# A change to a kernel

A Trainium2 kernel in raw Bass. Each change is traced through the code before it is run; then its result is given, and at the end why.

## The inputs

The reference program's inputs, by name, type and shape:

~~~text
x: float32 [8, 128, 256]
ctx_2048: float32 [8, 128, 256]
L0_attn_Wq: float32 [2048, 256]
L0_attn_Wk: float32 [512, 256]
L0_attn_Wv: float32 [512, 256]
L0_attn_Wo: float32 [256, 2048]
L0_xattn_ssm_kernel: float32 [16, 256]
L0_xattn_D: float32 [16]
L0_ffn_W_gate: float32 [16, 256]
L0_ffn_W_qkv: float32 [768, 256]
~~~

## The kernel

This version passes the check below. Parts that the changes do not touch are left out, as marked.

~~~python
import concourse.bass as bass
from concourse import mybir
from contextlib import ExitStack
FP32 = mybir.dt.float32
BF16 = mybir.dt.bfloat16
FP32R = mybir.dt.float32r
ALU = mybir.AluOpType
ACT = mybir.ActivationFunctionType
AX = mybir.AxisListType
P = 128
NB = 8
D = 256
C = D // P
NG = 4
HG = 4
NH = NG * HG
NS = 2
BH = NB // NS
TOK = BH * P
UNITS = NG * NS
XH = 16
HD = 8
NPAIR = HD * (HD + 1) // 2
PAIR_AT = [sum(HD - e for e in range(d)) for d in range(HD)]
FH = 16
FD = 16
FB = P // FD
FC = 4
CW = FC * FD
EPS = 1e-5
CONV = 4
COLS = ["K", "Q0", "Q1", "Q2", "Q3", "V"]
FRONT = ["K", "Q0", "Q1", "Q2", "Q3", "V", "C0"]
BODY = ["K", "Q0", "Q1", "Q2", "Q3", "C1", "C2", "C3", "C0", "V"]
LAST = ["C1", "C2", "C3"]
ROPED = ["K", "Q0", "Q1", "Q2", "Q3"]
def decoder_kernel(nc, xt_d, x_d, wqkv_d, wo_d, toep_d, dcoef_d, ctx_d, wf_d, cos_d, sin_d, ident_d,
                   anti_d, causal_d, blocks_d, ties_d, out_d):
    ctx = ExitStack()
    with ctx:
        def sb(name, shape, dt=FP32):
            return ctx.enter_context(nc.sbuf_tensor(name, shape, dt))
        def sem(name):
            return ctx.enter_context(nc.semaphore(name))
# ... lines 45 to 48 left out
        w_raw = sb("w_raw", [P, C, 6 * P])
# ... lines 50 to 80 left out
        head_hi = sb("head_hi", [P, 2, HG * P], FP32R)
        head_lo = sb("head_lo", [P, 2, HG * P], FP32R)
        stats = sb("stats", [P, BH, 6])
        mean_var1 = sb("mean_var1", [P, NB, 2])
        rstd1 = sb("rstd1", [P, NB])
        stats_of = [sb(f"stats{n}", [P, 6]) for n in (2, 3)]
        mean_var_of = [sb(f"mean_var{n}", [P, 2]) for n in (2, 3)]
        var_eps1 = sb("var_eps1", [P, NB])
        var_eps_of = [sb(f"var_eps{n}", [P, 1]) for n in (2, 3)]
        rstd_of = [sb(f"rstd{n}", [P, 1]) for n in (2, 3)]
        half_pow = sb("half_pow", [P, BH])
        carrier = sb("carrier", [P, 1])
        prod = q_rope[:, :, :, :].rearrange("p n h t -> p n (h t)").rearrange(
            "p n (a j i) -> p n a j i", j=HD, i=HD)
        kblock = x_hi[:, :, :, :].rearrange("p j n (h k) -> p j n h k", k=P)
        wf = sb("wf", [P, C, 3 * D + FH])
        qmix = rot[:, :, 0:D]
        mixT = t_cos[:, :, 0:D]
        x1 = v_tok[:, :, 0:D]
        x2 = v_tok[:, :, D:2 * D]
        x2T = k_rope[:, :, 0:D]
        qf = w_hi[:, :, 0:FC * P].rearrange("p j (c t) -> p j c t", t=P)
        gate = sb("gate", [P, FH])
        gexp = sb("gexp", [P, FH])
        gtop = sb("gtop", [P, 1])
        gneg = sb("gneg", [P, 1])
        gsum = sb("gsum", [P, 1])
        gprob = sb("gprob", [P, 1])
        gscore = sb("gscore", [P, FH])
        gbest = sb("gbest", [P, 1])
        chosen = sb("chosen", [P, FH])
        kv_masked = x_raw[:, 0, :].rearrange("p (n h d) -> p n h d", n=2, h=FH)
        kv_shared = sb("kv_shared", [P, 2, FD])
        krep = x_raw[:, 1, 0:P].rearrange("p (h d) -> p h d", d=FD)
        ksT = x_raw[:, 1, P:2 * P]
        ksT_hi = sb("ksT_hi", [P, P], FP32R)
        ksT_lo = sb("ksT_lo", [P, P], FP32R)
        vext = sb("vext", [P, NB, FD + 1])
        yden = sb("yden", [P, FH])
        ynorm = x_raw[:, 1, 2 * P:4 * P].rearrange("p (h d) -> p h d", d=FD)
        bank = [ctx.enter_context(nc.psum_tensor(f"bank{i}", [P, 512], FP32)) for i in range(8)]
        proj_bank = [bank[0], bank[1]]
        score_bank = [bank[2], bank[3]]
        probT_bank, headT_bank = bank[4], bank[5]
        acc_bank = [bank[6], bank[7]]
        front_bank = dict(zip(FRONT, [bank[0], bank[1], bank[6], bank[7], bank[4], bank[0], bank[1]]))
        fscore_bank = [bank[4], bank[5]]
        fprobT_bank = [bank[2], bank[3]]
        mix_bank, tf_bank, kvf_bank, y_bank = bank[0], bank[1], bank[6], bank[7]
        in_xt = sem("in_xt")
        x_hi_done = sem("x_hi_done")
        x_lo_done = sem("x_lo_done")
        w_hi_done = sem("w_hi_done")
        w_lo_done = sem("w_lo_done")
        wo_hi_done = sem("wo_hi_done")
        wo_lo_done = sem("wo_lo_done")
        in_w_first = sem("in_w_first")
        in_w = sem("in_w")
        in_wo = sem("in_wo")
        in_trig = sem("in_trig")
        in_ident = sem("in_ident")
        in_toep = [sem("in_toep0"), sem("in_toep1")]
        in_skip = sem("in_skip")
        in_ctx = sem("in_ctx")
        in_x = sem("in_x")
        in_ffn = sem("in_ffn")
        mask_done = sem("mask_done")
        const_set = sem("const_set")
        toep_done = sem("toep_done")
        proj_done = sem("proj_done")
        rot_done = sem("rot_done")
        cos_done = sem("cos_done")
        sin_done = sem("sin_done")
        rope_done = sem("rope_done")
        vT_done = sem("vT_done")
        v_turned = sem("v_turned")
        v_done = sem("v_done")
        conv_done = sem("conv_done")
        kv_done = sem("kv_done")
        scores_done = sem("scores_done")
        max_done = sem("max_done")
        exp_done = sem("exp_done")
        rden_done = sem("rden_done")
        norm_done = sem("norm_done")
        pt_done = sem("pt_done")
        ptcopy_done = sem("ptcopy_done")
        pv_done = sem("pv_done")
        head_hi_done = sem("head_hi_done")
        head_lo_done = sem("head_lo_done")
        wo_done = sem("wo_done")
        acc_done = sem("acc_done")
        ln1 = [sem(f"ln1_{n}") for n in ("stats", "aggr", "eps", "rstd", "out")]
        ln2 = [sem(f"ln2_{n}") for n in ("sum", "stats", "aggr", "eps", "rstd", "out")]
        ln3 = [sem(f"ln3_{n}") for n in ("sum", "stats", "aggr", "eps", "rstd", "out")]
        x1T_done = sem("x1T_done")
        qmix_done = sem("qmix_done")
        prod_done = sem("prod_done")
        near_done = sem("near_done")
        mixT_done = sem("mixT_done")
        mix_done = sem("mix_done")
        x2T_done = sem("x2T_done")
        x2_kept = sem("x2_kept")
        x2copy_done = sem("x2copy_done")
        gate_mm_done = sem("gate_mm_done")
        gate_done = sem("gate_done")
        kvf_done = sem("kvf_done")
        qT_done = sem("qT_done")
        qf_hi_done = sem("qf_hi_done")
        qf_lo_done = sem("qf_lo_done")
        gtop_done = sem("gtop_done")
        gneg_done = sem("gneg_done")
        gexp_done = sem("gexp_done")
        gprob_done = sem("gprob_done")
        gscore_done = sem("gscore_done")
        gbest_done = sem("gbest_done")
        chosen_done = sem("chosen_done")
        masked_done = sem("masked_done")
        shared_done = sem("shared_done")
        krep_done = sem("krep_done")
        vext_done = sem("vext_done")
        ksT_done = sem("ksT_done")
        kscopy_done = sem("kscopy_done")
        ks_lo_done = sem("ks_lo_done")
        kblock_lo_done = sem("kblock_lo_done")
        kblock_hi_done = sem("kblock_hi_done")
        fscores_done = sem("fscores_done")
        fmax_done = sem("fmax_done")
        fexp_done = sem("fexp_done")
        fpt_done = sem("fpt_done")
        fptcopy_done = sem("fptcopy_done")
        y_done = sem("y_done")
        yden_done = sem("yden_done")
        ynorm_done = sem("ynorm_done")
        stored = sem("stored")
        def proj_count(u, i):
            return len(FRONT) + len(BODY) * u + i + 1
        def item_bank(i):
            return proj_bank[(len(FRONT) + i) % 2]
        def rope_count(u_next, name):
            return len(ROPED) * u_next + ROPED.index(name) + 1
        def rope_parity(j_next, name):
            return (len(ROPED) * j_next + ROPED.index(name)) % 2
        def two_back(eng, done, n, k):
            if k >= 2:
                eng.wait_ge(done, 4 * n + k - 1)
        def at_least(eng, done, n, back):
            if not (isinstance(n, int) and n < back):
                eng.wait_ge(done, n - back + 1)
        block = ctx.enter_context(nc.Block())
        def phase_a(eng, unit):
            with eng.Fori(0, NG - 1, 1) as v:
                unit(v, 0, True, True)
                unit(v, 1, True, True)
            unit(NG - 1, 0, True, False)
            unit(NG - 1, 1, False, False)
        def phase_b(eng, seq, last_seq):
            with eng.Fori(0, NB // 2 - 2, 1) as w:
                seq(2 * w, 0)
                seq(2 * w + 1, 1)
            for b in range(NB - 4, NB):
                last_seq(b, b % 2)
        NEAR, FAR = range(0, HD // 2), range(HD // 2, HD)
        def pair_products(eng, b, j, distances):
            q = qmix[:, j, :].rearrange("p (a i) -> p a i", i=HD)
            pr = prod[:, j, :, :, :].rearrange("p a j i -> p a (j i)")
            y = y36[:, b, :, :, :].rearrange("p c h n -> p (c h) n")
            for d in distances:
                at, n = PAIR_AT[d], HD - d
                last = eng.tensor_tensor(pr[:, :, d * HD:d * HD + (n - 1) * (HD + 1) + 1:HD + 1],
                                         y[:, :, at:at + n], q[:, :, 0:n], ALU.mult)
                if d:
                    last = eng.tensor_tensor(pr[:, :, d:d + (n - 1) * (HD + 1) + 1:HD + 1],
                                             y[:, :, at:at + n], q[:, :, d:HD], ALU.mult)
            return last
        @block.sync
        def _(sp):
            def load_toep(u, j):
                if not (isinstance(u, int) and u <= 1):
                    sp.wait_ge(proj_done, proj_count(u - 2, BODY.index("C3")))
                sp.dma_start(toep[:, j, :, :], toep_d[:, bass.ds(2 * u, 2), :]).then_inc(in_toep[j], 16)
            sp.dma_start(x_raw[:, :, :], xt_d[:, 0, :, :]).then_inc(in_xt, 16)
            sp.dma_start(cos[:, :], cos_d).then_inc(in_trig, 16)
            sp.dma_start(sin[:, :], sin_d).then_inc(in_trig, 16)
            sp.dma_start(ctxT[:, :, :, :], ctx_d).then_inc(in_ctx, 16)
            load_toep(0, 0)
            sp.dma_start(dcoef[:, :], dcoef_d).then_inc(in_skip, 16)
            sp.dma_start(anti[:, :], anti_d).then_inc(in_skip, 16)
            sp.dma_start(ident[:, :], ident_d).then_inc(in_ident, 16)
            sp.wait_ge(x_lo_done, 1)
            sp.dma_start(x_raw[:, :, :], xt_d[:, 1, :, :]).then_inc(in_xt, 16)
            sp.dma_start(wo_raw[:, :, :], wo_d[:, 0:HG, :]).then_inc(in_wo, 16)
            load_toep(1, 1)
            sp.dma_start(x[:, :, :], x_d).then_inc(in_x, 16)
            with sp.Fori(0, NG - 1, 1) as v:
                sp.wait_ge(w_lo_done, 2 * v + 2)
                sp.dma_start(w_raw[:, :, :], wqkv_d[:, v + 1, :, :]).then_inc(in_w, 16)
                sp.wait_ge(wo_lo_done, v + 1)
                sp.dma_start(wo_raw[:, :, :], wo_d[:, bass.ds(HG * v + HG, HG), :]).then_inc(in_wo, 16)
                load_toep(2 * v + 2, 0)
                load_toep(2 * v + 3, 1)
            sp.dma_start(wf[:, :, :], wf_d).then_inc(in_ffn, 16)
            sp.dma_start(causal_raw[:, :], causal_d).then_inc(in_ffn, 16)
            sp.dma_start(blocks[:, :], blocks_d).then_inc(in_ffn, 16)
            sp.dma_start(ties[:, :], ties_d).then_inc(in_ffn, 16)
            with sp.Fori(0, NB, 1) as b:
                sp.wait_ge(ln3[5], b + 1)
                sp.dma_start(out_d[b, :, :], x[:, b, :]).then_inc(stored, 16)
            sp.wait_ge(stored, 16 * NB)
        @block.tensor
        def _(pe):
            def project(j, name, out, first=False):
                col = COLS.index(name) * P
                for n, (wp, xp) in enumerate(((w_hi, x_hi), (w_hi, x_lo), (w_lo, x_hi))):
                    if first and n == 1:
                        pe.wait_ge(x_lo_done, 1)
                    if first and n == 2:
                        pe.wait_ge(w_lo_done, 1)
                    for c in range(C):
                        last = pe.matmul(out[:, :], wp[:, c, col:col + P], xp[:, j, c, :],
                                         start=(c + n == 0), stop=(c == C - 1 and n == 2))
                last.then_inc(proj_done, 1)
            def v_turn(u_next, out):
                pe.wait_ge(vT_done, u_next + 1)
                for b in range(BH):
                    last = pe.transpose(out[:, b * P:(b + 1) * P], vT[:, b * P:(b + 1) * P], ident[:, :])
                last.then_inc(v_turned, 1)
            def conv(j, i, bank_out):
                hh, lb = i // 2, i % 2
                out = bank_out[:, 0:NB * NPAIR]
                for m in range(lb + 1):
                    tap = (lb - m) * P
                    last = pe.matmul(out, toep[:, j, hh, tap:tap + P],
                                     kv[:, j, m, hh * NB:(hh + 1) * NB, :],
                                     start=(m == 0), stop=(m == lb))
                last.then_inc(proj_done, 1)
            def scores(u, j, k):
                if k == 0:
                    pe.wait_ge(rope_done, len(ROPED) * (u + 1))
                if isinstance(u, int) and 4 * u + k < 2:
                    pass
                else:
                    pe.wait_ge(exp_done, 4 * u + k - 1)
                for h in range(HG):
                    last = pe.matmul(score_bank[k % 2][:, h * P:(h + 1) * P],
                                     q_rope[:, j, h, k * P:(k + 1) * P],
                                     k_rope[:, j, k * P:(k + 1) * P], start=True, stop=True)
                last.then_inc(scores_done, 1)
            pe.wait_ge(x_hi_done, 1)
            pe.wait_ge(w_hi_done, 1)
            for name in COLS:
                if name == "V":
                    pe.wait_ge(cos_done, 1)
                if name == "Q2":
                    pe.wait_ge(w_lo_done, 2)
                project(0, name, front_bank[name], first=(name == "K"))
            scores(0, 0, 0)
            pe.wait_ge(in_ident, 16)
            v_turn(0, front_bank["V"])
            scores(0, 0, 1)
            pe.wait_ge(cos_done, 2)
            pe.wait_ge(kv_done, 1)
            pe.wait_ge(toep_done, 1)
            conv(0, 0, front_bank["C0"])
            def bank_free(u, items, i):
                if i >= 2:
                    name, un = items[i - 2], u + 1
                else:
                    name, un = BODY[len(BODY) - 2 + i], u
                if name == "V":
                    pe.wait_ge(v_done, un + 1)
                elif name == "C0":
                    pe.wait_ge(conv_done, CONV * un + 1)
                elif name[0] == "C":
                    pe.wait_ge(conv_done, CONV * u + int(name[1]) + 1)
                else:
                    pe.wait_ge(cos_done, rope_count(un, name))
            def unit(v, j, has_next, has_more):
                u = 2 * v + j
                items = BODY if has_next else LAST
                def item(name):
                    if name not in items:
                        return
                    i = items.index(name)
                    bank_free(u, items, i)
                    if name == "C0":
                        pe.wait_ge(kv_done, u + 2)
                        pe.wait_ge(toep_done, u + 2)
                        conv(1 - j, 0, item_bank(i))
                    elif name[0] == "C":
                        conv(j, int(name[1]), item_bank(i))
                    else:
                        if name == "K" and j == 0:
                            pe.wait_ge(x_lo_done, 2)
                        if name in ("K", "Q2") and j == 1:
                            pe.wait_ge(w_lo_done, 2 * v + (3 if name == "K" else 4))
                        project(1 - j, name, item_bank(i))
                def turn(k):
                    t = 4 * u + k
                    pe.wait_ge(norm_done, t + 1)
                    if k:
                        pe.wait_ge(ptcopy_done, t)
                    for h in range(HG):
                        last = pe.transpose(probT_bank[:, h * P:(h + 1) * P],
                                            prob[:, k % 2, h * P:(h + 1) * P], ident[:, :])
                    last.then_inc(pt_done, 1)
                def values(k):
                    t = 4 * u + k
                    if k == 0:
                        pe.wait_ge(v_done, u + 1)
                    pe.wait_ge(ptcopy_done, t + 1)
                    if k:
                        pe.wait_ge(head_lo_done, t)
                    pe.matmul(headT_bank[:, :], v_tok[:, j, k * P:(k + 1) * P], probT[:, k % 2, :],
                              start=True, stop=True).then_inc(pv_done, 1)
                def output(k):
                    t = 4 * u + k
                    if k == 0:
                        pe.wait_ge(wo_lo_done, v + 1)
                    pe.wait_ge(head_lo_done, t + 1)
                    for h in range(HG):
                        for n, (hp, wp) in enumerate(((head_hi, wo_hi), (head_hi, wo_lo),
                                                      (head_lo, wo_hi))):
                            last = pe.matmul(acc_bank[k // 2][:, (k % 2) * D:(k % 2 + 1) * D],
                                             hp[:, k % 2, h * P:(h + 1) * P], wp[:, 4 * v + h, :],
                                             start=(h + n == 0), stop=(h == HG - 1 and n == 2))
                    last.then_inc(wo_done, 1)
                if not has_next:
                    item("C1")
                    turn(0)
                    item("C2")
                    item("C3")
                    scores(u, j, 2)
                    values(0)
                    turn(1)
                    scores(u, j, 3)
                    pe.wait_ge(conv_done, CONV * UNITS)
                    x1_turn(0, 0)
                    output(0)
                    values(1)
                    turn(2)
                    x1_turn(1, 1)
                    output(1)
                    values(2)
                    turn(3)
                    mix_turn(0, 0)
                    output(2)
                    values(3)
                    pe.wait_ge(in_ffn, 64)
                    x2_turn(0, 0)
                    gate_project(0, 0)
                    x1_turn(2, 0)
                    output(3)
                    return
                item("K")
                turn(0)
# ... lines 436 to 460 left out
            def x1_turn(b, j):
                pe.wait_ge(ln1[4], b + 1)
                if isinstance(b, int) and b == 1:
                    pe.wait_ge(qmix_done, 1)
                else:
# ... lines 466 to 469 left out
                last.then_inc(x1T_done, 1)
            def mix_turn(b, j):
                pe.wait_ge(mixT_done, b + 1)
                pe.wait_ge(qmix_done, NB if isinstance(b, int) and b == NB - 1 else b + 2)
                for c in range(C):
                    last = pe.transpose(mix_bank[:, c * P:(c + 1) * P], mixT[:, j, c * P:(c + 1) * P],
                                        ident[:, :])
                last.then_inc(mix_done, 1)
            def x2_turn(b, j):
                pe.wait_ge(ln2[5], b + 1)
                for c in range(C):
                    last = pe.transpose(mix_bank[:, c * P:(c + 1) * P], x2[:, j, c * P:(c + 1) * P],
                                        ident[:, :])
                last.then_inc(x2T_done, 1)
            def gate_project(b, j):
                pe.wait_ge(x2copy_done, b + 1)
                at_least(pe, qf_lo_done, b, 1)
                for c in range(C):
                    last = pe.matmul(tf_bank[:, D:D + FH], x2T[:, j, c * P:(c + 1) * P],
                                     wf[:, c, 3 * D:3 * D + FH], start=(c == 0), stop=(c == C - 1))
                last.then_inc(gate_mm_done, 1)
            def kv_project(b, j, c):
                if c == 0:
                    at_least(pe, masked_done, b, 1)
                last = pe.matmul(kvf_bank[:, :], x2T[:, j, c * P:(c + 1) * P], wf[:, c, D:3 * D],
                                 start=(c == 0), stop=(c == C - 1))
                if c == C - 1:
                    last.then_inc(kvf_done, 1)
            def query_project(b, j):
                if isinstance(b, int) and b == 0:
                    pe.wait_ge(gate_done, 1)
                else:
                    pe.wait_ge(kscopy_done, b + 1)
                for n in range(C):
                    for c in range(C):
                        last = pe.matmul(tf_bank[:, n * P:(n + 1) * P], wf[:, c, n * P:(n + 1) * P],
                                         x2T[:, j, c * P:(c + 1) * P], start=(c == 0), stop=(c == C - 1))
                last.then_inc(qT_done, 1)
            def key_turn(b):
                pe.wait_ge(krep_done, b + 1)
                if isinstance(b, int) and b == 0:
                    pe.wait_ge(qf_lo_done, 1)
                pe.transpose(tf_bank[:, 0:P], krep[:, :, :].rearrange("p n d -> p (n d)"),
                             ident[:, :]).then_inc(ksT_done, 1)
            def fscores(b, j, c):
                if c == 0:
                    pe.wait_ge(kblock_hi_done, b + 1)
                    pe.wait_ge(kblock_lo_done, b + 1)
                    pe.wait_ge(qf_lo_done, b + 1)
                out = fscore_bank[c % 2]
                own = slice(CW * (c % 2), CW * (c % 2 + 1))
                pe.matmul(out[:, :], qf[:, j, c, :], kblock[:, j, 0, :, :], start=True, stop=False)
                pe.matmul(out[:, :], qf[own, j, c, :], kblock[own, j, 1, :, :], start=False, stop=False)
                pe.matmul(out[:, :].rearrange("p (h k) -> p h k", k=P), identb[:, :],
                          causal[:, :].unsqueeze(1).to_broadcast([P, 4, P]),
                          start=False, stop=True).then_inc(fscores_done, 1)
            def fturn(b, c):
                pe.wait_ge(fexp_done, 4 * b + c + 1)
                for h in range(4):
                    last = pe.transpose(fprobT_bank[c % 2][:, h * P:(h + 1) * P],
                                        prob[:, c % 2, h * P:(h + 1) * P], ident[:, :])
                last.then_inc(fpt_done, 1)
            def fvalues(b, c):
                pe.wait_ge(fptcopy_done, 4 * b + c + 1)
                if c == 0:
                    pe.wait_ge(vext_done, b + 1)
                    at_least(pe, ynorm_done, b, 1)
                for h in range(4):
                    f = 4 * c + h
                    last = pe.matmul(y_bank[:, f * (FD + 1):(f + 1) * (FD + 1)],
                                     probT[:, c % 2, h * P:(h + 1) * P], vext[:, b, :],
                                     start=True, stop=True)
                last.then_inc(y_done, 1)
            phase_a(pe, unit)
            pe.wait_ge(acc_done, 2 * UNITS - 1)
            kv_project(0, 0, 0)
            kv_project(0, 0, 1)
            query_project(0, 0)
            mix_turn(1, 1)
            key_turn(0)
            x2_turn(1, 1)
            x1_turn(3, 1)
            gate_project(1, 1)
            pe.wait_ge(mask_done, 1)
            pe.wait_ge(acc_done, 2 * UNITS)
            fscores(0, 0, 0)
            fscores(0, 0, 1)
            kv_project(1, 1, 0)
            kv_project(1, 1, 1)
            fturn(0, 0)
            mix_turn(2, 0)
            fscores(0, 0, 2)
            key_turn(1)
            def seq(b, j):
                query_project(b + 1, 1 - j)
                fturn(b, 1)
                fscores(b, j, 3)
                x2_turn(b + 2, j)
                fvalues(b, 0)
                fturn(b, 2)
                x1_turn(b + 4, j)
                fvalues(b, 1)
                fscores(b + 1, 1 - j, 0)
                gate_project(b + 2, j)
                kv_project(b + 2, j, 0)
                kv_project(b + 2, j, 1)
                fvalues(b, 2)
                fturn(b, 3)
                fscores(b + 1, 1 - j, 1)
                mix_turn(b + 3, 1 - j)
                fturn(b + 1, 0)
                key_turn(b + 2)
                fvalues(b, 3)
                fscores(b + 1, 1 - j, 2)
            def last_seq(b, j):
                if b + 1 < NB:
                    query_project(b + 1, 1 - j)
                fturn(b, 1)
                fscores(b, j, 3)
                if b + 2 < NB:
                    x2_turn(b + 2, j)
                fvalues(b, 0)
                fturn(b, 2)
                if b + 1 < NB:
                    fscores(b + 1, 1 - j, 0)
                if b + 2 < NB:
                    gate_project(b + 2, j)
                fvalues(b, 1)
                fturn(b, 3)
                if b + 1 < NB:
                    fscores(b + 1, 1 - j, 1)
                if b + 2 < NB:
                    kv_project(b + 2, j, 0)
                    kv_project(b + 2, j, 1)
                fvalues(b, 2)
                if b + 3 < NB:
                    mix_turn(b + 3, 1 - j)
                if b + 1 < NB:
                    fturn(b + 1, 0)
                if b + 2 < NB:
                    key_turn(b + 2)
                if b + 1 < NB:
                    fscores(b + 1, 1 - j, 2)
                fvalues(b, 3)
            phase_b(pe, seq, last_seq)
        @block.scalar
        def _(act):
            act.dma_start(w_raw[:, :, 0:3 * P], wqkv_d[:, 0, :, 0:3 * P]).then_inc(in_w_first, 16)
            act.dma_start(w_raw[:, :, 3 * P:], wqkv_d[:, 0, :, 3 * P:]).then_inc(in_w, 16)
            def split_w(g, part, uses):
                if isinstance(g, int) and part == 0:
                    act.wait_ge(in_w_first, 16)
                elif isinstance(g, int) or part == 0:
                    act.wait_ge(in_w, 16 * g + 16)
                if uses is not None:
                    act.wait_ge(proj_done, uses)
                cols = slice(part * 3 * P, (part + 1) * 3 * P)
                act.copy(w_hi[:, :, cols], w_raw[:, :, cols]).then_inc(w_hi_done, 1)
            def split_wo(g):
                act.wait_ge(in_wo, 16 * g + 16)
                act.copy(wo_hi[:, bass.ds(HG * g, HG), :], wo_raw[:, :, :]).then_inc(wo_hi_done, 1)
            act.wait_ge(in_xt, 16)
            act.copy(x_hi[:, 0, :, :], x_raw[:, :, :]).then_inc(x_hi_done, 1)
            split_w(0, 0, None)
            split_w(0, 1, None)
            def rotate(u_next, j_next, name, bank_in, count):
                r, par = rope_count(u_next, name), rope_parity(j_next, name)
                act.wait_ge(proj_done, count)
                if not (isinstance(r, int) and r <= 2):
                    act.wait_ge(sin_done, r - 2)
                H2 = P // 2
                act.copy(rot[0:H2, par, :], bank_in[H2:P, :])
                act.copy(rot[H2:P, par, :], bank_in[0:H2, :]).then_inc(rot_done, 1)
            def copy_vT(bank_in, count):
                act.wait_ge(proj_done, count)
                act.copy(vT[:, :], bank_in[:, :]).then_inc(vT_done, 1)
            def copy_v(u_next, j_next, bank_in):
                act.wait_ge(v_turned, u_next + 1)
                act.copy(v_tok[:, j_next, :], bank_in[:, :]).then_inc(v_done, 1)
            def conv_copy(j, i, h, bank_in, count):
                act.wait_ge(proj_done, count)
                act.copy(y36[:, :, i % 2, h, :],
                         bank_in[:, 0:NB * NPAIR].rearrange("p (b n) -> p b n", b=NB)
                         ).then_inc(conv_done, 1)
            def exps(u, k):
                t = 4 * u + k
                act.wait_ge(max_done, t + 1)
                if not (isinstance(t, int) and t < 2):
                    act.wait_ge(pt_done, t - 1)
                for h in range(HG):
                    last = act.activation(prob[:, k % 2, h * P:(h + 1) * P],
                                          score_bank[k % 2][:, h * P:(h + 1) * P], ACT.Exp,
                                          bias=neg_max[:, k % 2, h:h + 1],
                                          accum_out=den[:, k % 2, h:h + 1])
                last.then_inc(exp_done, 1)
            for n, name in enumerate(ROPED):
                rotate(0, 0, name, front_bank[name], n + 1)
            act.wait_ge(in_xt, 32)
            act.copy(x_hi[:, 1, :, :], x_raw[:, :, :]).then_inc(x_hi_done, 1)
            copy_vT(front_bank["V"], FRONT.index("V") + 1)
            copy_v(0, 0, front_bank["V"])
            exps(0, 0)
            conv_copy(0, 0, 0, front_bank["C0"], FRONT.index("C0") + 1)
            split_wo(0)
            exps(0, 1)
            def unit(v, j, has_next, has_more):
                u = 2 * v + j
                items = BODY if has_next else LAST
                def item(name):
                    if name not in items:
                        return
                    at = items.index(name)
                    if name == "V":
                        copy_vT(item_bank(at), proj_count(u, at))
                    elif name == "C0":
                        conv_copy(1 - j, 0, 4 * v + 2 * j + 2, item_bank(at), proj_count(u, at))
                    elif name[0] == "C":
                        i = int(name[1])
                        conv_copy(j, i, 4 * v + 2 * j + i // 2, item_bank(at), proj_count(u, at))
                    else:
                        rotate(u + 1, j + 1, name, item_bank(at), proj_count(u, at))
                def head_copy(k):
                    t = 4 * u + k
                    act.wait_ge(pv_done, t + 1)
                    two_back(act, wo_done, u, k)
                    act.copy(head_hi[:, k % 2, :], headT_bank[:, :]).then_inc(head_hi_done, 1)
                if not has_next:
                    item("C1")
                    item("C2")
                    item("C3")
                    head_copy(0)
                    exps(u, 2)
                    mix_query(0, 0)
                    exps(u, 3)
                    head_copy(1)
                    mix_query(1, 1)
                    head_copy(2)
                    head_copy(3)
                    return
                item("K")
                item("Q0")
                head_copy(0)
                item("Q1")
                exps(u, 2)
                item("Q2")
                item("Q3")
                head_copy(1)
                item("C1")
                exps(u, 3)
                item("C2")
                if j == 0 and has_more:
                    split_w(v + 1, 0, proj_count(u, BODY.index("Q1")))
                item("C3")
                head_copy(2)
                exps(u + 1, 0)
                item("C0")
                if j == 1:
                    split_wo(v + 1)
                head_copy(3)
                item("V")
                if j == 0 and has_more:
                    split_w(v + 1, 1, proj_count(u, BODY.index("V")))
                copy_v(u + 1, 1 - j, item_bank(BODY.index("V")))
                exps(u + 1, 1)
            def mix_query(b, j):
                act.wait_ge(x1T_done, b + 1)
                at_least(act, prod_done, b, 2)
                act.copy(qmix[:, j, :], mix_bank[:, 0:D]).then_inc(qmix_done, 1)
            def x2_copy(b, j):
                act.wait_ge(x2T_done, b + 1)
                act.copy(x2T[:, j, :], mix_bank[:, 0:D]).then_inc(x2copy_done, 1)
            def keep_x2(b, j):
                act.wait_ge(ln2[5], b + 1)
                act.copy(x[:, b, :], x2[:, j, :]).then_inc(x2_kept, 1)
            def gate_copy(b):
                act.wait_ge(gate_mm_done, b + 1)
                at_least(act, chosen_done, b, 1)
                act.copy(gate[:, :], tf_bank[:, D:D + FH]).then_inc(gate_done, 1)
            def query_hi(b, j):
                act.wait_ge(qT_done, b + 1)
                queries = tf_bank[:, 0:D].rearrange("p (n t) -> p n t", t=P)
                for r in range(2):
                    own = slice(CW * r, CW * (r + 1))
                    last = act.mul(qf[own, j, r::2, :], queries[own, :, :], FD ** -0.5)
                last.then_inc(qf_hi_done, 1)
            def gate_exp(b):
                act.wait_ge(gneg_done, b + 1)
                at_least(act, gprob_done, b, 1)
                act.activation(gexp[:, :], gate[:, :], ACT.Exp, bias=gneg[:, 0:1],
                               accum_out=gsum[:, 0:1]).then_inc(gexp_done, 1)
            def key_copy(b):
                act.wait_ge(ksT_done, b + 1)
                at_least(act, kblock_lo_done, b, 1)
                act.copy(ksT[:, :], tf_bank[:, 0:P])
                act.copy(ksT_hi[:, :], tf_bank[:, 0:P]).then_inc(kscopy_done, 1)
            def block_keys_hi(b, j):
                if isinstance(b, int) and b == 0:
                    act.wait_ge(in_ffn, 64)
                act.wait_ge(kscopy_done, b + 1)
                for c in range(FC):
                    last = act.activation(kblock[:, j, 0, c, :], ksT_hi[:, :].bitcast(FP32), ACT.Copy,
                                          scale=blocks[:, c:c + 1])
                last.then_inc(kblock_hi_done, 1)
            def fexps(b, c):
                act.wait_ge(fmax_done, 4 * b + c + 1)
                for h in range(4):
                    last = act.activation(prob[:, c % 2, h * P:(h + 1) * P],
                                          fscore_bank[c % 2][:, h * P:(h + 1) * P], ACT.Exp,
                                          bias=neg_max[:, c % 2, h:h + 1])
                last.then_inc(fexp_done, 1)
            def fprob_copy(b, c):
                act.wait_ge(fpt_done, 4 * b + c + 1)
                act.copy(probT[:, c % 2, :], fprobT_bank[c % 2][:, :]).then_inc(fptcopy_done, 1)
# ... lines 783 to 800 left out
            block_keys_hi(1, 1)
            def seq(b, j):
                query_hi(b + 1, 1 - j)
                fexps(b, 2)
                fprob_copy(b, 1)
                x2_copy(b + 2, j)
                mix_query(b + 4, j)
                keep_x2(b + 2, j)
                fexps(b, 3)
                fprob_copy(b, 2)
                gate_copy(b + 2)
                fexps(b + 1, 0)
                gate_exp(b + 2)
                fprob_copy(b, 3)
                fexps(b + 1, 1)
                key_copy(b + 2)
                fprob_copy(b + 1, 0)
                block_keys_hi(b + 2, j)
            def last_seq(b, j):
                if b + 1 < NB:
                    query_hi(b + 1, 1 - j)
                fexps(b, 2)
                fprob_copy(b, 1)
                if b + 2 < NB:
                    x2_copy(b + 2, j)
                fexps(b, 3)
                fprob_copy(b, 2)
                if b + 2 < NB:
                    gate_copy(b + 2)
                if b + 1 < NB:
                    fexps(b + 1, 0)
                if b + 2 < NB:
                    gate_exp(b + 2)
                    keep_x2(b + 2, j)
                fprob_copy(b, 3)
                if b + 1 < NB:
                    fexps(b + 1, 1)
                if b + 2 < NB:
                    key_copy(b + 2)
                if b + 1 < NB:
                    fprob_copy(b + 1, 0)
                if b + 2 < NB:
                    block_keys_hi(b + 2, j)
            phase_b(act, seq, last_seq)
        @block.vector
        def _(dve):
            def take_cos(u_next, j_next, name, bank_in):
                r, par = rope_count(u_next, name), rope_parity(j_next, name)
                dve.wait_ge(rot_done, r)
                if not (isinstance(r, int) and r <= 2):
                    dve.wait_ge(rope_done, r - 2)
                dve.tensor_tensor(t_cos[:, par, :].rearrange("p (b t) -> p b t", b=BH),
                                  bank_in[:, :].rearrange("p (b t) -> p b t", b=BH),
                                  cos[:, :].unsqueeze(1).to_broadcast([P, BH, P]),
                                  ALU.mult).then_inc(cos_done, 1)
            def add_sin(u_next, j_next, name):
# ... lines 857 to 859 left out
                else:
                    dst = q_rope[:, j_next % 2, int(name[1]), :]
                dve.wait_ge(cos_done, r)
                dve.wait_ge(sin_done, r)
# ... lines 864 to 867 left out
            def split_lo(lo, raw, hi, hi_ready, count, done):
                dve.wait_ge(hi_ready, count)
                dve.tensor_tensor(lo, raw, hi.bitcast(FP32), ALU.subtract).then_inc(done, 1)
            def split_w(g, part):
                cols = slice(part * 3 * P, (part + 1) * 3 * P)
                split_lo(w_lo[:, :, cols], w_raw[:, :, cols], w_hi[:, :, cols], w_hi_done,
                         2 * g + part + 1, w_lo_done)
            def add_skip(u, j):
                dve.wait_ge(in_toep[j], 8 * (u - j) + 16)
                for hh in range(2):
                    last = dve.scalar_tensor_tensor(toep[:, j, hh, 0:P], anti[:, :],
                                                    dcoef[:, bass.ds(2 * u + hh, 1)],
                                                    toep[:, j, hh, 0:P], ALU.mult, ALU.add)
                last.then_inc(toep_done, 1)
# ... lines 882 to 892 left out
            def row_max(u, k):
                t = 4 * u + k
                dve.wait_ge(scores_done, t + 1)
                dve.tensor_reduce(neg_max[:, k % 2, :],
                                  score_bank[k % 2][:, :].rearrange("p (h k) -> p h k", h=HG),
                                  axis=AX.X, op=ALU.max, negate=True).then_inc(max_done, 1)
            def invert(u, k):
                t = 4 * u + k
                dve.wait_ge(exp_done, t + 1)
                dve.reciprocal(rden[:, k % 2, :], den[:, k % 2, :]).then_inc(rden_done, 1)
# ... lines 903 to 907 left out
            def unit(v, j, has_next, has_more):
                u = 2 * v + j
                def cos_item(name):
                    take_cos(u + 1, j + 1, name, item_bank(BODY.index(name)))
                def add_item(name):
                    add_sin(u + 1, j + 1, name)
                def prob_copy(k):
                    t = 4 * u + k
                    dve.wait_ge(pt_done, t + 1)
                    two_back(dve, pv_done, u, k)
                    dve.tensor_copy(probT[:, k % 2, :], probT_bank[:, :]).then_inc(ptcopy_done, 1)
                def head_low(k):
                    t = 4 * u + k
                    dve.wait_ge(head_hi_done, t + 1)
                    dve.tensor_tensor(head_lo[:, k % 2, :], headT_bank[:, :],
                                      head_hi[:, k % 2, :].bitcast(FP32), ALU.subtract
                                      ).then_inc(head_lo_done, 1)
                def accumulate(a):
                    dve.wait_ge(wo_done, 4 * u + 2 * a + 2)
                    if a == 0:
                        dve.wait_ge(in_x, 16)
                    own = x[:, j * BH + 2 * a:j * BH + 2 * a + 2, :]
                    dve.tensor_tensor(own, acc_bank[a][:, :].rearrange("p (b n) -> p b n", b=2), own,
                                      ALU.add).then_inc(acc_done, 1)
# ... lines 932 to 986 left out
                invert(u, 3)
                if j == 0 and has_more:
                    split_w(v + 1, 0)
                head_low(2)
# ... lines 991 to 993 left out
                head_low(3)
                if j == 0 and has_more:
                    split_w(v + 1, 1)
                row_max(u + 1, 1)
# ... lines 998 to 1011 left out
            def first_apply(b, j):
                dve.wait_ge(ln1[3], b // BH + 1 if isinstance(b, int) else NS)
                at_least(dve, ln2[5], b, 2)
                dve.tensor_scalar(x1[:, j, :], x[:, b, :], mean_var1[:, b, 0:1], rstd1[:, bass.ds(b, 1)],
                                  ALU.subtract, ALU.mult).then_inc(ln1[4], 1)
            def norm_stats(n, ln, b, src):
                dve.wait_ge(ln[0], b + 1)
                dve.bn_stats(stats_of[n][:, :], src).then_inc(ln[1], 1)
            def norm_aggr(n, ln, b):
                dve.wait_ge(ln[1], b + 1)
                dve.memset(carrier[:, :], 0.0)
                dve.bn_aggr(mean_var_of[n][:, :], stats_of[n][:, :]).then_inc(ln[2], 1)
            def norm_eps(n, ln, b):
                dve.wait_ge(ln[2], b + 1)
                dve.tensor_scalar(var_eps_of[n][:, :], mean_var_of[n][:, 1:2], EPS, None, ALU.add
                                  ).then_inc(ln[3], 1)
            def norm_apply(n, ln, b, src, out):
                dve.wait_ge(ln[4], b + 1)
                dve.tensor_scalar(out, src, mean_var_of[n][:, 0:1], rstd_of[n][:, 0:1],
                                  ALU.subtract, ALU.mult).then_inc(ln[5], 1)
            def second_apply(b, j):
                at_least(dve, x2_kept, b, 2)
                norm_apply(0, ln2, b, x1[:, j, :], x2[:, j, :])
            def mix_sum(b, j):
                dve.wait_ge(prod_done, b + 1)
                at_least(dve, mix_done, b, 2)
                dve.tensor_reduce(mixT[:, j, :], prod[:, j, :, :, :], axis=AX.X, op=ALU.add
                                  ).then_inc(mixT_done, 1)
            def add_mix(b, j):
                dve.wait_ge(mix_done, b + 1)
                dve.wait_ge(ln1[4], b + 1)
                dve.tensor_tensor(x1[:, j, :], mix_bank[:, 0:D], x1[:, j, :], ALU.add).then_inc(ln2[0], 1)
            def mix_norm(b, j):
                add_mix(b, j)
                norm_stats(0, ln2, b, x1[:, j, :])
                norm_aggr(0, ln2, b)
                norm_eps(0, ln2, b)
                second_apply(b, j)
# ... lines 1050 to 1093 left out
            def frow_max(b, c):
                dve.wait_ge(fscores_done, 4 * b + c + 1)
                dve.tensor_reduce(neg_max[:, c % 2, :],
                                  fscore_bank[c % 2][:, :].rearrange("p (h k) -> p h k", h=4),
                                  axis=AX.X, op=ALU.max, negate=True).then_inc(fmax_done, 1)
            y = y_bank[:, 0:FH * (FD + 1)].rearrange("p (h d) -> p h d", h=FH)
            y_flat = ynorm[:, :, :].rearrange("p h d -> p (h d)")
            def y_invert(b):
                dve.wait_ge(y_done, 4 * b + 4)
                dve.reciprocal(yden[:, :], y[:, :, FD]).then_inc(yden_done, 1)
            def y_scale(b):
                dve.wait_ge(yden_done, b + 1)
                dve.tensor_tensor(ynorm[:, :, :], y[:, :, 0:FD],
                                  yden[:, :].unsqueeze(2).to_broadcast([P, FH, FD]), ALU.mult
                                  ).then_inc(ynorm_done, 1)
            def add_ffn(b):
                dve.wait_ge(ynorm_done, b + 1)
                dve.wait_ge(x2_kept, b + 1)
                dve.tensor_tensor(y_flat, y_flat, x[:, b, :],
                                  ALU.add).then_inc(ln3[0], 1)
# ... lines 1114 to 1131 left out
            query_lo(1, 1)
            def seq(b, j):
                first_apply(b + 4, j)
                frow_max(b, 3)
                mix_sum(b + 3, 1 - j)
                frow_max(b + 1, 0)
                gating(b + 2)
                share(b + 2)
                frow_max(b + 1, 1)
                add_mix(b + 3, 1 - j)
                norm_stats(0, ln2, b + 3, x1[:, 1 - j, :])
                y_invert(b)
                norm_aggr(0, ln2, b + 3)
                y_scale(b)
                norm_eps(0, ln2, b + 3)
                add_ffn(b)
                norm_stats(1, ln3, b, y_flat)
                frow_max(b + 1, 2)
                norm_aggr(1, ln3, b)
                second_apply(b + 3, 1 - j)
                norm_eps(1, ln3, b)
                query_lo(b + 2, j)
                norm_apply(1, ln3, b, y_flat, x[:, b, :])
            def last_seq(b, j):
                frow_max(b, 3)
                if b > NB - 4:
                    norm_apply(1, ln3, b - 1, y_flat, x[:, b - 1, :])
                if b + 1 < NB:
                    frow_max(b + 1, 0)
                if b + 3 < NB:
                    mix_sum(b + 3, 1 - j)
                if b + 2 < NB:
                    gating(b + 2)
                if b + 1 < NB:
                    frow_max(b + 1, 1)
                if b + 2 < NB:
                    share(b + 2)
                if b + 3 < NB:
                    add_mix(b + 3, 1 - j)
                    norm_stats(0, ln2, b + 3, x1[:, 1 - j, :])
                if b + 1 < NB:
                    frow_max(b + 1, 2)
                y_invert(b)
                if b + 3 < NB:
                    norm_aggr(0, ln2, b + 3)
                y_scale(b)
                if b + 3 < NB:
                    norm_eps(0, ln2, b + 3)
                add_ffn(b)
                norm_stats(1, ln3, b, y_flat)
                norm_aggr(1, ln3, b)
                if b + 3 < NB:
                    second_apply(b + 3, 1 - j)
                norm_eps(1, ln3, b)
                if b + 2 < NB:
                    query_lo(b + 2, j)
            phase_b(dve, seq, last_seq)
            norm_apply(1, ln3, NB - 1, y_flat, x[:, NB - 1, :])
        @block.gpsimd
        def _(pool):
            def pairs(u_next, head, buf, distances=range(HD)):
                if not (isinstance(u_next, int) and u_next <= 1):
                    pool.wait_ge(proj_done, proj_count(u_next - 2, BODY.index("C3")))
                src = ctxT[:, :, bass.ds(head * NB, 2 * NB), :]
# ... lines 1196 to 1201 left out
            def times_sin(u_next, j_next, name):
                r, par = rope_count(u_next, name), rope_parity(j_next, name)
                pool.wait_ge(rot_done, r)
                if not (isinstance(r, int) and r <= 2):
                    pool.wait_ge(rope_done, r - 2)
                pool.tensor_tensor(t_sin[:, par, :].rearrange("p (b t) -> p b t", b=BH),
                                   rot[:, par, :].rearrange("p (b t) -> p b t", b=BH),
                                   sin[:, :].unsqueeze(1).to_broadcast([P, BH, P]), ALU.mult
                                   ).then_inc(sin_done, 1)
# ... lines 1211 to 1215 left out
            def split_wo(g):
                pool.wait_ge(wo_hi_done, g + 1)
                heads = bass.ds(HG * g, HG)
                pool.tensor_tensor(wo_lo[:, heads, :], wo_raw[:, :, :], wo_hi[:, heads, :].bitcast(FP32),
                                   ALU.subtract).then_inc(wo_lo_done, 1)
            def normalize(u, k):
                pool.wait_ge(rden_done, 4 * u + k + 1)
                own = prob[:, k % 2, :].rearrange("p (h k) -> p h k", h=HG)
                pool.tensor_tensor(own, own, rden[:, k % 2, :].unsqueeze(2).to_broadcast([P, HG, P]),
                                   ALU.mult).then_inc(norm_done, 1)
# ... lines 1226 to 1228 left out
            def unit(v, j, has_next, has_more):
                u = 2 * v + j
                def sin_item(name):
                    times_sin(u + 1, j + 1, name)
                if not has_next:
                    pool.wait_ge(const_set, 1)
                    power(rstd1[:, 0:BH], var_eps1[:, 0:BH], ln1, 1)
                    pool.wait_ge(conv_done, CONV * UNITS)
                    normalize(u, 2)
                    pool.wait_ge(qmix_done, 1)
                    products(0, 0, FAR)
                    normalize(u, 3)
                    return
                sin_item("K")
                sin_item("Q0")
                sin_item("Q1")
                normalize(u, 2)
                sin_item("Q2")
                sin_item("Q3")
                pairs(u + 1, 4 * v + 2 * j + 2, 1 - j)
                normalize(u, 3)
                normalize(u + 1, 0)
                if j == 1:
                    split_wo(v + 1)
                normalize(u + 1, 1)
            def second_power(b):
                power(rstd_of[0][:, :], var_eps_of[0][:, :], ln2, b + 1)
            def products(b, j, distances):
                if distances[0] == 0:
                    pool.wait_ge(qmix_done, b + 1)
                    at_least(pool, mixT_done, b, 2)
                last = pair_products(pool, b, j, distances)
                if distances[-1] == HD - 1:
                    last.then_inc(prod_done, 1)
# ... lines 1263 to 1271 left out
            def power(dst, src, ln, count):
                pool.wait_ge(ln[-3], count)
                pool.tensor_tensor(dst, src, half_pow[:, 0:dst.shape[1]], ALU.pow).then_inc(ln[-2], 1)
# ... lines 1275 to 1287 left out
            block_keys(1, 1)
            def seq(b, j):
                products(b + 4, j, NEAR)
                products(b + 4, j, FAR)
                second_power(b + 3)
                block_keys(b + 2, j)
                power(rstd_of[1][:, :], var_eps_of[1][:, :], ln3, b + 1)
            def last_seq(b, j):
                if b + 3 < NB:
                    second_power(b + 3)
                if b + 2 < NB:
                    block_keys(b + 2, j)
                power(rstd_of[1][:, :], var_eps_of[1][:, :], ln3, b + 1)
            phase_b(pool, seq, last_seq)
def _layouts(a):
    import numpy as np
    f = np.float32
    x = np.asarray(a["x"]).reshape(NB * P, D)
    L = {}
    L["xt"] = x.T.reshape(C, P, NS, TOK).transpose(1, 2, 0, 3)
    L["x"] = x.reshape(NB, P, D).transpose(1, 0, 2)
    wq = np.asarray(a["L0_attn_Wq"]).reshape(NG, HG * P, D)
    wk = np.asarray(a["L0_attn_Wk"]).reshape(NG, P, D)
    wv = np.asarray(a["L0_attn_Wv"]).reshape(NG, P, D)
    w = np.concatenate([wk, wq, wv], axis=1)
    L["wqkv"] = w.transpose(0, 2, 1).reshape(NG, C, P, 6 * P).transpose(2, 0, 1, 3)
    L["wo"] = np.asarray(a["L0_attn_Wo"]).T.reshape(NH, P, D).transpose(1, 0, 2)
    filt = np.asarray(a["L0_xattn_ssm_kernel"])
# ... lines 1316 to 1334 left out
def kernel(**inputs):
    import concourse.bacc as bacc
    from concourse.bass_utils import run_bass_kernel_spmd
    nc = bacc.Bacc("TRN2", target_bir_lowering=False, num_devices=1)
    arrays, args = {}, []
    for name, a in _layouts(inputs).items():
        arrays[f"in_{name}"] = a
        args.append(nc.dram_tensor(f"in_{name}", a.shape, mybir.dt.from_np(a.dtype),
                                   kind="ExternalInput").ap())
    out = nc.dram_tensor("out", (NB, P, D), FP32, kind="ExternalOutput").ap()
# ... lines 1345 to 1348 left out
~~~

## The check

Each version is built for the chip and then run in the instruction-level simulator with its race detector on. The run must end, and the outputs must be finite and agree with the reference within bounds. A version can fail by a data race, a semaphore race, a deadlock, NaN or inf, wrong values, a read of memory that it has not written, or a refusal by the build. The simulator fills memory that was never written with NaN and refuses most reads of bytes that still belong to an earlier tile.

## Change 1, to the kernel above

~~~diff
--- before.py
+++ after.py
@@ -228,15 +228,14 @@
                 eng.wait_ge(done, n - back + 1)
         block = ctx.enter_context(nc.Block())
         def phase_a(eng, unit):
-            with eng.Fori(0, NG - 1, 1) as v:
+            for v in range(NG - 1):
                 unit(v, 0, True, True)
                 unit(v, 1, True, True)
             unit(NG - 1, 0, True, False)
             unit(NG - 1, 1, False, False)
         def phase_b(eng, seq, last_seq):
-            with eng.Fori(0, NB // 2 - 2, 1) as w:
-                seq(2 * w, 0)
-                seq(2 * w + 1, 1)
+            for b in range(NB - 4):
+                seq(b, b % 2)
             for b in range(NB - 4, NB):
                 last_seq(b, b % 2)
         NEAR, FAR = range(0, HD // 2), range(HD // 2, HD)
@@ -271,7 +270,7 @@
             sp.dma_start(wo_raw[:, :, :], wo_d[:, 0:HG, :]).then_inc(in_wo, 16)
             load_toep(1, 1)
             sp.dma_start(x[:, :, :], x_d).then_inc(in_x, 16)
-            with sp.Fori(0, NG - 1, 1) as v:
+            for v in range(NG - 1):
                 sp.wait_ge(w_lo_done, 2 * v + 2)
                 sp.dma_start(w_raw[:, :, :], wqkv_d[:, v + 1, :, :]).then_inc(in_w, 16)
                 sp.wait_ge(wo_lo_done, v + 1)
@@ -282,7 +281,7 @@
             sp.dma_start(causal_raw[:, :], causal_d).then_inc(in_ffn, 16)
             sp.dma_start(blocks[:, :], blocks_d).then_inc(in_ffn, 16)
             sp.dma_start(ties[:, :], ties_d).then_inc(in_ffn, 16)
-            with sp.Fori(0, NB, 1) as b:
+            for b in range(NB):
                 sp.wait_ge(ln3[5], b + 1)
                 sp.dma_start(out_d[b, :, :], x[:, b, :]).then_inc(stored, 16)
             sp.wait_ge(stored, 16 * NB)
~~~

### Trace

1. The hunks in order.
 - `phase_a`: v becomes a Python int 0..2. It feeds `unit` on PE, ACT, DVE and Pool, and so every count and `bass.ds` index built from v.
 - `phase_b`: b becomes int 0..3 and feeds `seq`. Parity is `b % 2`.
 - sync, weight loop: v int. It touches w_raw, wo_raw, toep and the semaphores in_w, in_wo, in_toep.
 - sync, output loop: b int 0..7. It touches x, out_d and stored.

2. Trip counts. NG - 1 = 3 gives v = 0, 1, 2 on both sides. NB // 2 - 2 = 2 gave b = 0,1 and 2,3; range(4) gives 0, 1, 2, 3 with parities 0, 1, 0, 1. The order is unchanged, and no arithmetic moves.

3. What else can change? Every branch on `isinstance(..., int)` now sees an int inside the loops, so each has to be tested.
 - `load_toep`: u is 2v+2 or 2v+3, at least 2, so the wait on proj_done stays.
 - `scores`: within the loops, 4u + k for u=0, k=2 is 2, which is not below 2, so the exp_done wait stays.
 - `rotate`, `take_cos`, `times_sin`: u_next is at least 1, so r is at least 6 and `r <= 2` is false.
 - `exps`: t is at least 2, so the pt_done wait is kept.

4. Phase b helpers. `first_apply(b + 4, j)`: b // BH + 1 for 4..7 is 2, equal to NS, the old value. `mix_turn(b + 3)` reaches 6, not 7, so b + 2 is used as before. `query_project(b + 1)`, `key_turn(b + 2)` and `block_keys_hi(b + 2)` never see 0. `x1_turn(b + 4)` never sees 1.

5. `at_least(eng, done, n, back)` drops its wait when an int n is below back. `fvalues(0, 0)` uses n=0, back=1: the old wait was ynorm_done >= 0, always true, so nothing is lost. The others, such as `x2_kept` with n=3, `mix_done` with n=3, `prod_done` with n=4 and `chosen_done` with n=2, back=1, are all kept.

6. ACT `split_w(g, part, uses)` has the branches `if isinstance(g, int) and part == 0: act.wait_ge(in_w_first, 16)` and `elif isinstance(g, int) or part == 0: act.wait_ge(in_w, 16 * g + 16)`. The loop body calls `split_w(v + 1, 0, ...)` at j=0. With a register v, part 0 took the second branch: in_w >= 32 for g=1. With v=0 as int, g=1 is an int and part is 0, so the first branch is taken: in_w_first >= 16. That semaphore is raised only by the first load of w_raw, long complete by then. Part 1 now waits in_w >= 32, but it comes later in the unit.

7. Does another wait cover the load for part 0? The load is SP's `sp.dma_start(w_raw[:, :, :], wqkv_d[:, v + 1, :, :]).then_inc(in_w, 16)`, issued after w_lo_done >= 2. The copy is `act.copy(w_hi[:, :, cols], w_raw[:, :, cols])` with cols 0:384. Its remaining wait is proj_done >= proj_count(0, 2) = 7 + 0 + 2 + 1 = 10. That counts PE matmuls of the already loaded group 0 and says nothing of the DMA. The loads behind it on SP (wo_raw, toep) are consumed later: `split_wo(v + 1)` at j=1, toep_done 3 for u+1=2. The Trainium skill's DMA page states that data has landed only once the completion semaphore has its full increment, and that a shared queue gives no completion order.

8. Could a printed DVE or Pool wait carry in_w? DVE `split_lo` waits only w_hi_done, raised by ACT's own copy, and then reads w_raw too. Pool's printed lines do not touch in_w. Parts of `unit` on DVE are left out; the printed weight split there depends on ACT.

9. Later trips: g=2 and g=3 behave alike, with in_w_first still at 16. After g=1, part 1 waits in_w >= 32, which orders the earlier load but not the next one. So three part-0 copies are unordered with the DMA that writes their source. The old w_raw bytes are finite weights, so a lost race would give wrong values rather than NaN.

10. The sync loops: `ln3[5]` >= b + 1 and `stored` 128 are unchanged. Int indices such as `bass.ds(HG * g, HG)` already occur with g=0.

11. Weighing: steps 3 to 5 and 10 leave the order intact. Step 6 removes the only wait between the w_raw DMA write and the ACT read in every loop trip. This missing order exists on every schedule and is met in unit 0, before any output. Wrong weights are a possible consequence, ranked below it. A data race on w_raw is the expected failure.

Verdict before the run: it fails with a data race (chance of passing: 3 in 100).

### Result

The version failed with a data race.

~~~text
RaceCondition: Single-core race (core 0)
READ(w_raw) without proper synchronization with prior op WRITE(w_raw) that updates in_w to 32, but this READ only waited on in_w >= 16. The prior op is SDMA packets on HWDGE queue of SP (qSPDynamicHW) engines 0,1,2,3,4,5,6,7,8,9,10,11,12,13,14,15 (#12 on engine 0).
Prior Instruction I-66 :  SP DMACopy wait:S[w_lo_done]>=2 out=[dt.float32@w_raw_set:[[1536, 128], [1, 1536]]] in=[dt.float32@in_wqkv_set+1536:[[6144, 128], [1, 1536]]] queue=qSPDynamicHW mode=Copy oob_is_err=True cce_op=AluOpType.bypass single_packet=False ant_dge_precooked=True  update:S[in_w]+=16
Current Instruction I-2213 : ACT TensorCopy wait:S[proj_done]>=10 out=[dt.float32r@w_hi_set:[[1536, 128], [768, 2], [1, 384]]] in=[dt.float32@w_raw_set:[[1536, 128], [768, 2], [1, 384]]]  update:S[w_hi_done]++1
~~~

## Trying a fix

Step 6 found it. I-66 is SP's group-1 load, raising in_w to 32; I-2213 is ACT's part-0 copy in `split_w(1, 0, 10)`, whose last in_w wait was the prologue's 16. Only g = 0 may take the in_w_first branch.

~~~diff
--- before.py
+++ after.py
@@ -617,5 +617,5 @@
             act.dma_start(w_raw[:, :, 3 * P:], wqkv_d[:, 0, :, 3 * P:]).then_inc(in_w, 16)
             def split_w(g, part, uses):
-                if isinstance(g, int) and part == 0:
+                if isinstance(g, int) and g == 0 and part == 0:
                     act.wait_ge(in_w_first, 16)
                 elif isinstance(g, int) or part == 0:
~~~

For g = 1, 2, 3, part 0 now waits in_w >= 32, 48, 64, as in the passing kernel; part 1 repeats that count harmlessly. The DVE split follows through w_hi_done. `pairs(1, ...)` also loses a wait, proj_done >= 5, but Pool's earlier rot_done waits already imply it. The remaining risk is a similar integer test in the left-out lines, which is likely small. Chance of passing: 92 in 100.

The patched version passed the check.

The run confirms that sending g = 1, 2 and 3 to the in_w wait clears the fault, in the simulator; the patched version was not run on a chip. The patch cures it: part 0 gets its load wait back and the loops stay unrolled. Part 1's repeated wait adds no order, because ACT has already waited for that count in part 0. No overlap of the passing kernel is given up.

## Why change 1 failed

The deciding rule is on the Trainium skill's DMA page: a DMA's data has landed only when its completion semaphore has the full increment. Before the change, `elif isinstance(g, int) or part == 0:` protected the part-0 copy, since a register g is no int; part 1 followed it on ACT. The patch restores that order. With change 1 alone a chip would be exposed too: ACT could split stale or mixed weights. The resulting values were not run.

The trace in hindsight. The forecast was right, and steps 6 and 7 decided it. Step 3 set out to test every int branch, yet left out Pool's `pairs`: u_next = 1 now skips proj_done >= 7 - 10 + 7 + 1 = 5. The skip is harmless: `sin_item("Q3")` comes before it and waits rot_done >= 10, and ACT raised those counts only after waiting proj_done >= 8 and more. The patched version keeps the skip and passed, which agrees with steps 3 to 5. Step 9's races for g = 2 and g = 3 follow from the code but were not run to a report. Step 8 noted that parts of DVE's `unit` are left out; the reported pair does not depend on them.

To carry over. When a register loop is unrolled into Python ints, re-evaluate each `isinstance(..., int)` branch that its values reach, and check that the waits that remain, on the same engine or through another one, still order each access after the work it depends on. For a DMA's data, that work is done only at the full increment of its completion semaphore.
